# A change to a kernel

A Trainium2 kernel in raw Bass. Each change is traced through the code before it is run; then its result is given, and at the end why.

## The reference

~~~python
import numpy as np
import jax
import jax.numpy as jnp
def _softmax(x, axis=-1):
    return jax.nn.softmax(x, axis=axis)
def _gelu(x):
    return jax.nn.gelu(x, approximate=True)
def _silu(x):
    return jax.nn.silu(x)
def _sigmoid(x):
    return jax.nn.sigmoid(x)
def _layernorm(x, axis=-1, eps=1e-05):
    m = jnp.mean(x, axis=axis, keepdims=True)
    v = jnp.var(x, axis=axis, keepdims=True)
    return (x - m) / jnp.sqrt(v + eps)
def _scatter_add(tgt, idx, src, axis=0):
    return tgt.at[idx].add(src)
def _segment_sum(src, seg, n):
    return jax.ops.segment_sum(src, seg, n)
kernel_name = 'mk_gnn_ffn_d1_gnn_r16_7a6314'
def setup_inputs(seed: int=0):
    np.random.seed(seed)
    _w = jnp.asarray
    def _rec_inputs():
        import jax
        import jax.numpy as jnp
        _gk = jax.random.key(seed)
        x = -0.0003713 + 1 * jax.random.normal(jax.random.fold_in(_gk, 1), (3125, 256), jnp.float32)
        _s = jax.random.randint(jax.random.fold_in(_gk, 2), (50000,), 0, 3125, jnp.int32)
        _d = jax.random.randint(jax.random.fold_in(_gk, 3), (50000,), 0, 3125, jnp.int32)
        _loop = jnp.arange(3125, dtype=jnp.int32)
        src = jnp.concatenate([_s, _d, _loop])
        dst = jnp.concatenate([_d, _s, _loop])
        _o = jnp.argsort(dst, stable=True)
        src = src[_o]
        dst = dst[_o]
        return (x, src, dst)
    x, src, dst = _rec_inputs()
    def _L0_gnn_setup():
        import jax, jax.numpy as jnp
        import numpy as np
        N_NODES = 3125
        N_HYPEREDGES = 3125
        E = 20000
        D = 256
        def _prelu(x, a):
            return jnp.where(x >= 0, x, a * x)
        def _hypergraph_conv(x, hei, W, b, num_nodes, num_edges):
            src = hei[0]
            he = hei[1]
            xw = x @ W.T
            ones = jnp.ones((hei.shape[1],), x.dtype)
            deg_n = jax.ops.segment_sum(ones, src, num_segments=num_nodes)
            deg_e = jax.ops.segment_sum(ones, he, num_segments=num_edges)
            d_inv = jnp.where(deg_n > 0, 1.0 / deg_n, 0.0)
            b_inv = jnp.where(deg_e > 0, 1.0 / deg_e, 0.0)
            edge_feat = b_inv[:, None] * jax.ops.segment_sum(xw[src], he, num_segments=num_edges)
            out = d_inv[:, None] * jax.ops.segment_sum(edge_feat[he], src, num_segments=num_nodes)
            return out + b
        key = jax.random.key(seed)
        ks = jax.random.split(key, 6)
        std = np.sqrt(2.0 / D)
        x = jax.random.normal(ks[0], (N_NODES, D), dtype=jnp.float32)
        hyper_edge_index = jax.random.randint(ks[1], (2, E), 0, N_HYPEREDGES, dtype=jnp.int64)
        W1 = jax.random.normal(ks[2], (D, D), dtype=jnp.float32) * std
        b1 = jnp.zeros((D,), jnp.float32)
        W2 = jax.random.normal(ks[3], (D, D), dtype=jnp.float32) * std
        b2 = jnp.zeros((D,), jnp.float32)
        prelu_a = jnp.asarray(0.25, jnp.float32)
        return {'x': x, 'W1': W1, 'b1': b1, 'W2': W2, 'b2': b2, 'prelu_a': prelu_a, 'hyper_edge_index': hyper_edge_index}
    _L0_gnn_all = _L0_gnn_setup()
    _L0_gnn_in = {k: v for k, v in _L0_gnn_all.items() if k in ('W1', 'b1', 'W2', 'b2', 'prelu_a')}
    del _L0_gnn_all
    def _L0_ffn_setup():
        import jax, jax.numpy as jnp
        import numpy as np
        B, T, D, H, E = (16, 256, 256, 512, 8)
        key = jax.random.key(seed)
        ks = jax.random.split(key, 5)
        x = jax.random.normal(ks[0], (B, T, D), dtype=jnp.float32)
        gate_w = jax.random.normal(ks[1], (D, E), dtype=jnp.float32) * 0.02
        gate_b = jnp.zeros((E,), dtype=jnp.float32)
        W1 = jax.random.normal(ks[2], (E, D, H), dtype=jnp.float32) * 0.02
        b1 = jnp.zeros((E, H), dtype=jnp.float32)
        W2 = jax.random.normal(ks[3], (E, H, D), dtype=jnp.float32) * 0.02
        b2 = jnp.zeros((E, D), dtype=jnp.float32)
        return {'x': x, 'gate_w': gate_w, 'gate_b': gate_b, 'W1': W1, 'b1': b1, 'W2': W2, 'b2': b2}
    _L0_ffn_all = _L0_ffn_setup()
    _L0_ffn_in = {k: v for k, v in _L0_ffn_all.items() if k in ('gate_w', 'gate_b', 'W1', 'b1', 'W2', 'b2')}
    del _L0_ffn_all
    return {'x': x, 'src': src, 'dst': dst, 'L0_gnn_W1': _L0_gnn_in['W1'], 'L0_gnn_b1': _L0_gnn_in['b1'], 'L0_gnn_W2': _L0_gnn_in['W2'], 'L0_gnn_b2': _L0_gnn_in['b2'], 'L0_gnn_prelu_a': _L0_gnn_in['prelu_a'], 'L0_ffn_gate_w': _L0_ffn_in['gate_w'], 'L0_ffn_gate_b': _L0_ffn_in['gate_b'], 'L0_ffn_W1': _L0_ffn_in['W1'], 'L0_ffn_b1': _L0_ffn_in['b1'], 'L0_ffn_W2': _L0_ffn_in['W2'], 'L0_ffn_b2': _L0_ffn_in['b2']}
def reference(x, src, dst, L0_gnn_W1, L0_gnn_b1, L0_gnn_W2, L0_gnn_b2, L0_gnn_prelu_a, L0_ffn_gate_w, L0_ffn_gate_b, L0_ffn_W1, L0_ffn_b1, L0_ffn_W2, L0_ffn_b2):
    import jax
    import jax.numpy as jnp
    def _L0_gnn_ref(x, W1, b1, W2, b2, prelu_a, hyper_edge_index):
        import jax, jax.numpy as jnp
        import numpy as np
        N_NODES = 3125
        N_HYPEREDGES = 3125
        E = 20000
        D = 256
        def _prelu(x, a):
            return jnp.where(x >= 0, x, a * x)
        def _hypergraph_conv(x, hei, W, b, num_nodes, num_edges):
            src = hei[0]
            he = hei[1]
            xw = x @ W.T
            ones = jnp.ones((hei.shape[1],), x.dtype)
            deg_n = jax.ops.segment_sum(ones, src, num_segments=num_nodes)
            deg_e = jax.ops.segment_sum(ones, he, num_segments=num_edges)
            d_inv = jnp.where(deg_n > 0, 1.0 / deg_n, 0.0)
            b_inv = jnp.where(deg_e > 0, 1.0 / deg_e, 0.0)
            edge_feat = b_inv[:, None] * jax.ops.segment_sum(xw[src], he, num_segments=num_edges)
            out = d_inv[:, None] * jax.ops.segment_sum(edge_feat[he], src, num_segments=num_nodes)
            return out + b
        out = _hypergraph_conv(x, hyper_edge_index, W1, b1, N_NODES, N_HYPEREDGES)
        out = _prelu(out, prelu_a)
        out = _hypergraph_conv(out, hyper_edge_index, W2, b2, N_NODES, N_HYPEREDGES)
        out = out + x
        out = _prelu(out, prelu_a)
        return out
    def _L0_ffn_ref(x, gate_w, gate_b, W1, b1, W2, b2):
        import jax, jax.numpy as jnp
        import numpy as np
        B, T, D, H, E = (16, 256, 256, 512, 8)
        Bb, Tt, Dd = x.shape
        Ee = gate_w.shape[1]
        xf = x.reshape(-1, Dd)
        N = xf.shape[0]
        logits = xf @ gate_w + gate_b
        probs = jax.nn.softmax(logits, axis=-1)
        top2_vals, top2_idx = jax.lax.top_k(probs, 2)
        cw = jnp.zeros((N, Ee), dtype=xf.dtype).at[jnp.arange(N)[:, None], top2_idx].add(top2_vals)
        def step(acc, params):
            w1, bb1, w2, bb2, we = params
            h = jax.nn.gelu(xf @ w1 + bb1, approximate=False)
            y = h @ w2 + bb2
            return (acc + we[:, None] * y, None)
        out, _ = jax.lax.scan(step, jnp.zeros_like(xf), (W1, b1, W2, b2, cw.T))
        return out.reshape(Bb, Tt, Dd)
    edge_index = jnp.stack([src, dst])
    x = x + _L0_gnn_ref(_layernorm(x, axis=-1), L0_gnn_W1, L0_gnn_b1, L0_gnn_W2, L0_gnn_b2, L0_gnn_prelu_a, edge_index)
    x = x + _L0_ffn_ref(_layernorm(x, axis=-1)[None], L0_ffn_gate_w, L0_ffn_gate_b, L0_ffn_W1, L0_ffn_b1, L0_ffn_W2, L0_ffn_b2)[0]
    return x
_drawn_inputs = setup_inputs
def setup_inputs(seed=0):
    import zlib
    import numpy as np
    out = dict(_drawn_inputs(seed))
    spreads = {'L0_gnn_b1': (0.0, 0.1),
     'L0_gnn_b2': (0.0, 0.1),
     'L0_ffn_gate_b': (0.0, 0.717),
     'L0_ffn_b1': (0.0, 0.8),
     'L0_ffn_b2': (0.0, 0.522)}
    factors = {'L0_gnn_W1': 5.094, 'L0_ffn_gate_w': 3.339, 'L0_ffn_W1': 4.764, 'L0_ffn_W2': 4.476}
    for name, (base, spread) in spreads.items():
        noise = np.random.default_rng([zlib.crc32(name.encode()), seed]).standard_normal(out[name].shape)
        drawn = base * np.exp(spread * noise) if base else spread * noise
        out[name] = jnp.asarray(drawn.astype(out[name].dtype))
    for name, factor in factors.items():
        out[name] = (out[name] * factor).astype(out[name].dtype)
    return out
~~~

## The kernel

This version passes the check below. Parts that the changes do not touch are left out, as marked.

~~~python
from contextlib import ExitStack
import concourse.bass as bass
from concourse import mybir
ALU = mybir.AluOpType
ACT = mybir.ActivationFunctionType
AX = mybir.AxisListType
F32 = mybir.dt.float32
F16 = mybir.dt.float16
I32 = mybir.dt.int32
U32 = mybir.dt.uint32
P = 128
GROUP = 5
# ... lines 13 to 19 left out
TOP = 2
# ... lines 21 to 23 left out
    def one(self):
        self.n += 1
        return 1
def gnn_moe_kernel(nc, x, src, dst, gW1, gb1, gW2, gb2, prelu_a, gate_w, gate_b, W1, b1, W2, b2, out):
    N, D = x.shape
    E = src.shape[0]
    NE, _, H = W1.shape
    NT = -(-N // P)
    TAIL = N - (NT - 1) * P
    NG = N // GROUP
    NS = NG // STRIP_GROUPS
    SROWS = GROUP * STRIP_GROUPS
    GC = GROUP * NT
    NPAD = NT * P
# ... lines 38 to 48 left out
    TGROUPS = [(0, 7), (7, 6), (13, 6), (19, 6)]
    BLOCKS = [(b, 4) for b in range(0, NT - 5, 4)] + [(NT - 5, 3), (NT - 2, 2)]
    HALVES = [(0, 13), (13, NS)]
    CAP = NPAD
    ETILES = (TOP * N + NE * (P - 1)) // P
    with ExitStack() as ctx:
        def sb(name, shape, dt):
            return ctx.enter_context(nc.sbuf_tensor(name, shape, dt))
        def sig(name):
# ... lines 58 to 68 stand in the diff
        region = sb("region", [P, NE * EW], F16)
        feat = region[:, 0:NT * 2 * D].rearrange("p (a c) -> p a c", c=2 * D)
        strips = region[:, NT * 2 * D:NT * 2 * D + 4 * NPAD].rearrange("p (k n) -> p k n", k=4)
        SPARE = NT * 2 * D + 4 * NPAD
        ef = sb("ef", [P, NS, 2 * D], F16)
        blocks = sb("blocks", [P, 3, 13, 512], F16)
        stT = sb("stT", [P, 2, FB, 512], F32)
        edge_cols = sb("edge_cols", [P, 2, 2, NG], F32)
# ... lines 77 to 82 left out
        part_f = sb("part_f", [P, 1], F32)
        ident_h = sb("ident_h", [P, P], F16)
# ... lines 85 to 119 left out
        e_row = sb("e_row", [P, NE], F32)
# ... lines 121 to 129 left out
        pick = sb("pick", [P, NT, TOP, NE], F32)
        pick_h = sb("pick_h", [P, 4, NE], F16)
        cmps = sb("cmps", [P, 2, 4, NE, NE], F32)
        cmp_a, cmp_b = cmps[:, 0], cmps[:, 1]
# ... lines 134 to 140 stand in the diff
        ssum = sb("ssum", [P, 3], F32)
        sW1, sW2, sH, iW1, iW2 = [sb(n, [P, 1], F32) for n in ("sW1", "sW2", "sH", "iW1", "iW2")]
        tiles_i = sb("tiles_i", [P, NE], I32)
        tiles_f = sb("tiles_f", [P, NE], F32)
        base_f = sb("base_f", [P, NE], F32)
        ends_f = sb("ends_f", [P, NE], F32)
        tcol = sb("tcol", [P, ETILES], F32)
        tile_e = sb("tile_e", [P, ETILES], F32)
# ... lines 149 to 157 stand in the diff
        word_i = flat[:, W5:2 * W5].bitcast(I32)
        place_i = flat[:, 2 * W5:3 * W5].bitcast(I32)
        tile_i = flat[:, 3 * W5:4 * W5].bitcast(I32)
        dest_i = flat[:, 4 * W5:5 * W5].bitcast(I32)
        blk_f = blocks[:, :, :, :].rearrange("p a b c -> p (a b c)").bitcast(F32)
        OH_RING = 4
        OHW = 4 * P * 2 // 2
        ohA, ohQ = [blk_f[:, k * OH_RING * OHW:(k + 1) * OH_RING * OHW].bitcast(F16).rearrange(
            "p (o g c r) -> p o g c r", o=OH_RING, g=4, r=2) for k in range(2)]
        CMP_RING, CMP_ROW = 20, NG + NG % 2
        below = blk_f[:, 0:CMP_RING * CMP_ROW // 2].bitcast(F16).rearrange("p (k g) -> p k g", k=CMP_RING)
        first_word = blk_f[:, 2 * NCHUNK + 3 * EROW + WINDOW:2 * NCHUNK + 3 * EROW + WINDOW + NG]
        first_word_i = flat[:, 0:NG].bitcast(I32)
        src_i = blk_f[:, 2 * NCHUNK:2 * NCHUNK + EROW].bitcast(I32)
        dst_i = blk_f[:, 2 * NCHUNK + EROW:2 * NCHUNK + 2 * EROW].bitcast(I32)
        word_f = blk_f[:, 2 * NCHUNK + 2 * EROW:2 * NCHUNK + 3 * EROW]
# ... lines 174 to 193 stand in the diff
        TRIO = 3
        assert EDGE_COLS % TRIO == 0 and P * EDGE_COLS <= NCHUNK * CHUNK + WINDOW
        g_words, g_place, g_dst, g_all, g_code = [blk_f[:, k * EDGE_COLS:(k + 1) * EDGE_COLS] for k in range(5)]
        g_words_i, g_int = g_words.bitcast(I32), g_code.bitcast(I32)
        G_AT = 5 * EDGE_COLS
        G_OH = NT * SROWS + 1
        g_ohc = blk_f[:, G_AT:G_AT + TRIO * G_OH // 2 + 1].bitcast(F16)
# ... lines 201 to 206 left out
        ps = ctx.enter_context(nc.psum_tensor("ps", [P, 8, 512], F32))
# ... lines 208 to 213 left out
        s_zeros, s_rows_zeroed = sig("zeros_made"), sig("rows_zeroed")
# ... lines 215 to 232 left out
        s_stage = [sig(f"stage_loaded_{b}") for b in range(2)]
        s_restage = [sig(f"stage_loaded_again_{b}") for b in range(2)]
        s_stage_used, s_parts = sig("stage_used"), sig("expert_parts")
        s_b1, s_b1_norm, s_norm_sums, s_norms_summed, s_norm_roots, s_scales = [sig(n) for n in (
            "b1_loaded", "b1_norm", "norm_sums", "norms_summed", "norm_roots", "scales_made")]
        s_ynorm, s_u, s_x_added, s_var2, s_std2 = [sig(n) for n in ("residual_rows", "layer_rows", "x_added", "variances_2", "deviations_2")]
        s_y, s_y_high, s_y_rest = sig("y_rows"), sig("y_high"), sig("y_rest")
        s_y_turned, s_ycol, s_logits, s_logits_out = sig("y_turned"), sig("y_copied"), sig("logits_summed"), sig("logits_copied")
# ... lines 241 to 255 stand in the diff
        TILES = [(b0, b0 + bn) for b0, bn in BLOCKS]
        QUAD_BANKS = (0, 1, 7)
        OUTS = [(a0, min(a0 + 6, NT - 1)) for a0 in range(0, NT - 1, 6)]
# ... lines 259 to 275 left out
        def general_begins(e):
# ... lines 277 to 281 left out
            e.wait_ge(s_rows_zeroed, 16)
# ... lines 283 to 347 left out
        def general_vector(e):
# ... lines 349 to 371 left out
            for s in range(NS):
# ... lines 373 to 401 left out
                else:
                    e.tensor_tensor(dinv[:, :], dinv[:, :], ps[:, 7, 0:NT], ALU.add).then_inc(s_general, 1)
# ... lines 404 to 413 left out
        def sync_program(e):
# ... lines 415 to 426 left out
            e.dma_start(win_dram, bass.AP(tensor=word_dram.tensor, offset=0, ap=[[CHUNK, NCHUNK], [1, WINDOW]])).then_inc(s_windows, 16)
# ... lines 428 to 434 stand in the diff
                e.wait_ge(s_turned_out, len(TGROUPS) * (s + 1))
# ... lines 436 to 450 left out
                    e.dma_start(stage[:, s % 2, :].rearrange("p (b n) -> p b n", b=piece.shape[1]), piece).then_inc(s_stage[s % 2], 16)
# ... lines 452 to 466 stand in the diff
                    h = (layer * NB + bi) * 2 + hi
# ... lines 468 to 472 left out
                    e.dma_start(blocks[0:SROWS, h % 3, 0:s1 - s0, 0:bn * P],
                                dstside_dram.rearrange("s p n -> p s n")[:, s0:s1, b0 * P:(b0 + bn) * P]).then_inc(s_block[h % 3], 16)
        def pool_program(e):
# ... lines 476 to 481 left out
            for t in range(NG // 125):
                e.indirect_dma_start(out=win[0:125, t, :], out_offset=None, in_=win_dram,
                                     in_offset=bass.IndirectOffsetOnAxis(ap=start_u[0:125, t:t + 1], axis=0)).then_inc(s_gathered, 16)
            for a in range(NT):
                e.wait_ge(s_hbuf, a + 1)
                e.wait_ge(s_feat_high, a + 1)
                e.tensor_tensor(feat[:, a, D:2 * D], hbuf[:, a % 4, :], feat[:, a, 0:D], ALU.subtract).then_inc(s_feat, 1)
# ... lines 489 to 503 left out
            e.wait_ge(s_row_ids, 1)
# ... lines 505 to 526 stand in the diff
        def pool_finish(e, bi):
            for a in range(*TILES[bi]):
                e.wait_ge(s_u, a + 1)
                e.tensor_tensor(xt[:, a, :], xt[:, a, :], work[:, a % 4, :], ALU.add).then_inc(s_x_added, 1)
            for a in range(*TILES[bi]):
                e.wait_ge(s_y_high, a + 1)
                e.tensor_tensor(yrow[:, a % 8, D:2 * D], ybuf[:, a % 4, :], yrow[:, a % 8, 0:D], ALU.subtract).then_inc(s_y_rest, 1)
        def pool_split(e, bi):
            n = 2 * H
            for i in range(3 * bi, min(3 * bi + 3, 2 * NE)):
                at = i * 2 * n
                e.wait_ge(s_stage_used, 2 * NE + 2 * i + 2)
                e.tensor_tensor(region[:, at + n:at + 2 * n], stage[:, i % 2, :], region[:, at:at + n], ALU.subtract).then_inc(s_parts, 1)
# ... lines 540 to 542 left out
        def pool_send(e, bi):
            e.wait_ge(s_rows_zeroed, 16)
            e.wait_ge(s_p1, 2 * NS)
            e.wait_ge(s_places, bi + 1)
            for a in range(*TILES[bi]):
                rows = P if a < NT - 1 else TAIL
                e.wait_ge(s_y_rest, a + 1)
                for c in range(TOP):
                    e.indirect_dma_start(out=sent_dram, out_offset=bass.IndirectOffsetOnAxis(ap=node_row_u[0:rows, a, c:c + 1], axis=0),
                                         in_=yrow[0:rows, a % 8, :], in_offset=None).then_inc(s_sent[a % 8], 16)
        def scalar_program(e):
            e.dma_start(xt[:, 0:NT - 1, :], x[0:(NT - 1) * P, :].rearrange("(a q) f -> q a f", q=P)).then_inc(s_x, 16)
            e.wait_ge(s_x_clear, 1)
            e.dma_start(xt[0:TAIL, NT - 1, :], x[(NT - 1) * P:N, :]).then_inc(s_x, 16)
            e.dma_start(gw1[:, :, :], gW1.rearrange("(b p) f -> p b f", p=P)).then_inc(s_weights, 16)
# ... lines 558 to 565 left out
            for s in range(NS):
                if s == 2:
                    scalar_weight_norms(e)
                for qi, (q0, qn) in enumerate(QUADS):
# ... lines 570 to 575 left out
                    e.activation(strip_view[:, q0 * GROUP:(q0 + qn) * GROUP, :], ps[:, QUAD_BANKS[n % 3], 0:qn * GC].rearrange("p (j a) -> p j a", a=NT),
                                 ACT.Copy).then_inc(s_quad, 1)
                    if s == 0:
                        for a in range(NT * qi // NQ, NT * (qi + 1) // NQ):
                            e.wait_ge(s_norm, 1)
                            e.activation(feat[:, a, 0:D], xt[:, a, :], ACT.Identity, bias=nmr_s[:, a:a + 1], scale=rstd_s[:, a:a + 1]).then_inc(s_feat_high, 1)
# ... lines 582 to 619 left out
            e.dma_start(b2rows, b2.rearrange("n d -> (n d)").partition_broadcast(P)).then_inc(s_b2_rows, 16)
            for t in range(ETILES + 2):
                if t < ETILES:
                    b = t % 2
                    e.wait_ge(s_biased, t + 1)
                    e.activation(hid[:, b, :], hid[:, b, :], ACT.Gelu).then_inc(s_gelu, 1)
                if 1 <= t <= ETILES:
                    b = (t - 1) % 2
                    e.wait_ge(s_hidden_turned, t)
# ... lines 629 to 634 stand in the diff
                e.activation(work[:, b, :], gw1[:, b, :], ACT.Square, accum_out=nrm[:, b:b + 1]).then_inc(s_wnorm, 1)
            e.wait_ge(s_wnorm, FB)
            e.activation(nrm[:, :], nrm[:, :], ACT.Sqrt).then_inc(s_wnorm, 1)
        def scalar_turned(e, s, k):
            a0, an = TGROUPS[k]
# ... lines 640 to 646 left out
        def scalar_high(e, s, bank):
            e.wait_ge(s_p1, s + 1)
            e.wait_ge(s_binv, s + 1)
            e.activation(ef[0:SROWS, s, 0:D], ps[0:SROWS, bank, 0:D], ACT.Copy, scale=binv[0:SROWS, s:s + 1]).then_inc(s_high, 1)
        def scalar_block(e, layer, bi):
# ... lines 652 to 656 left out
            for fb in range(FB):
                e.activation(stT[:, n % 2, fb, 0:w], ps[:, 2 * (n % 2) + fb, 0:w], ACT.Copy).then_inc(s_p2_out, 1)
        def scalar_finish(e, bi):
            b0, b1_ = TILES[bi]
# ... lines 661 to 680 left out
        def scalar_gate(e, bi):
            bn = BLOCKS[bi][1]
# ... lines 683 to 696 left out
        def tensor_program(e):
# ... lines 698 to 718 left out
            for s in range(NS):
                if s == 2:
                    tensor_graph_weights(e)
                for qi, (q0, qn) in enumerate(QUADS):
                    n = s * NQ + qi
                    bank = QUAD_BANKS[n % 3]
# ... lines 725 to 740 left out
            for s in range(NS):
                bank = 6 + s % 2
                counts = strips[:, s % 4, 0:NT * SROWS].rearrange("p (a j) -> p a j", j=SROWS)
# ... lines 744 to 778 left out
        def tensor_strip_part(e, s, k):
            counts = strips[:, s % 2, 0:NT * SROWS].rearrange("p (a j) -> p a j", j=SROWS)
            if k == 0:
                e.wait_ge(s_quad, NQ * (s + 1))
            if k < len(TGROUPS):
                a0, an = TGROUPS[k]
# ... lines 785 to 853 left out
        def tensor_logits(e, bi):
            b0, b1_ = TILES[bi]
# ... lines 856 to 877 left out
        def tensor_ranks(e, bi):
            bank = 6 + bi % 2
# ... lines 880 to 883 left out
            e.matmul(ps[:, bank, 256:256 + n], tri_h[:, :], ph, start=True, stop=True)
            e.matmul(ps[:, bank, 320:320 + n], ones_sq[:, :], ph, start=True, stop=True).then_inc(s_ranked, 1)
        def tensor_experts(e):
# ... lines 887 to 897 stand in the diff
                offset[t] = e.value_load(off_w[0:1, t:t + 1], min_val=0, max_val=(NE - 1) * EW)
# ... lines 899 to 902 left out
                for i, (xp, wp, fb) in enumerate(terms):
                    ins = e.matmul(ps[:, b, :], xcol[:, b, (xp * FB + fb) * P:(xp * FB + fb + 1) * P],
                                   region[:, bass.ds(offset[t] + (wp * FB + fb) * H, H)], start=i == 0, stop=i == len(terms) - 1)
# ... lines 906 to 914 left out
            def result(t):
# ... lines 916 to 918 left out
                if t >= 2:
                    e.wait_ge(s_result_out, t - 1)
# ... lines 921 to 937 left out
        def vector_program(e):
            v = Tally()
            def settle():
                e.wait_ge(vstep, v.n)
# ... lines 942 to 1049 left out
            vector_logits(e, NB - 1, v)
            vector_gate(e, NB - 1, v, settle)
# ... lines 1052 to 1068 stand in the diff
            settle()
            e.tensor_scalar(place_i[0:125, :], word_i[0:125, :], P - 1, None, ALU.bitwise_and).then_inc(vstep, v.one())
# ... lines 1071 to 1080 left out
            e.tensor_tensor(code_f[0:125, :], code_f[0:125, :], tile_i[0:125, :], ALU.add).then_inc(vstep, v.one())
            settle()
            e.tensor_scalar(code_f[0:125, :], code_f[0:125, :], -1.0, float(P - 1), ALU.max, ALU.min).then_inc(s_codes, 1)
# ... lines 1084 to 1180 left out
        def vector_second_layer(e, bi, v, settle):
            b0, b1_ = TILES[bi]
# ... lines 1183 to 1214 left out
        def vector_logits(e, bi, v):
            b0, b1_ = TILES[bi]
# ... lines 1217 to 1219 left out
        def vector_gate(e, bi, v, settle):
            b0, bn = BLOCKS[bi]
            shp3, shp4 = [P, bn, NE], [P, bn, NE, NE]
            p3, c3, r3, l3 = pr[:, 0:bn, :], cw[:, 0:bn, :], rank[:, 0:bn, :], place[:, 0:bn, :]
            ca, cb = cmp_a[:, 0:bn], cmp_b[:, 0:bn]
# ... lines 1225 to 1252 left out
            if b0 + bn == NT:
                e.tensor_scalar(rank[:, bn - 1, :], rank[:, bn - 1, :], valid[:, 0:1], None, ALU.mult).then_inc(vstep, v.one())
# ... lines 1255 to 1257 left out
            e.tensor_copy(pick_h[:, 0:bn, :], r3).then_inc(s_picked, 1)
            e.tensor_tensor(c3, p3, r3, ALU.mult)
            e.tensor_tensor(ca, r3.rearrange("p a (o k) -> p a o k", o=1).broadcast_to(shp4), low, ALU.mult).then_inc(vstep, v.one())
            settle()
            e.tensor_reduce(l3, ca, AX.X, ALU.add).then_inc(vstep, v.one())
            settle()
            e.tensor_tensor(pick[:, b0:b0 + bn, 1, :], l3, r3, ALU.mult).then_inc(vstep, v.one())
            settle()
            e.tensor_tensor(pick[:, b0:b0 + bn, 0, :], r3, pick[:, b0:b0 + bn, 1, :], ALU.subtract).then_inc(vstep, v.one())
        def vector_places(e, bi, v, settle):
            b0, bn = BLOCKS[bi]
            bank = 6 + bi % 2
            c3, l3, cb = cw[:, 0:bn, :], place[:, 0:bn, :], cmp_b[:, 0:bn]
            shp3 = [P, bn, NE]
            n = bn * NE
            e.wait_ge(s_ranked, bi + 1)
            for k in range(bn):
                settle()
                e.tensor_tensor(runs[:, b0 + k + 1, :], ps[:, bank, 320 + k * NE:320 + (k + 1) * NE], runs[:, b0 + k, :], ALU.add).then_inc(vstep, v.one())
            settle()
            e.tensor_tensor(l3, ps[:, bank, 256:256 + n].rearrange("p (a k) -> p a k", k=NE), runs[:, b0:b0 + bn, :], ALU.add).then_inc(s_ranks_out, 1)
# ... lines 1279 to 1289 stand in the diff
            def along(ap, n):
                return ap.rearrange("p (o k) -> p o k", o=1).broadcast_to([P, n, NE])
            e.wait_ge(s_places, NB)
            settle()
            e.tensor_scalar(tiles_f[:, :], runs[:, NT, :], float(P - 1), None, ALU.add).then_inc(vstep, v.one())
# ... lines 1295 to 1301 left out
            e.tensor_tensor(cmp_a[:, 0], lower[:, :, :], along(tiles_f[:, :], NE), ALU.mult).then_inc(vstep, v.one())
            settle()
            e.tensor_reduce(base_f[:, :], cmp_a[:, 0], AX.X, ALU.add).then_inc(vstep, v.one())
            settle()
            e.tensor_tensor(ends_f[:, :], base_f[:, :], tiles_f[:, :], ALU.add).then_inc(vstep, v.one())
            over = tile_cmp[:, 0]
            e.wait_ge(s_p2, 4 * NB)
            settle()
            e.tensor_tensor(over, tcol[:, :].rearrange("p (t o) -> p t o", o=1).broadcast_to([P, ETILES, NE]), along(ends_f[:, :], ETILES), ALU.is_ge).then_inc(vstep, v.one())
            settle()
            e.tensor_reduce(tile_e[:, :], over, AX.X, ALU.add).then_inc(vstep, v.one())
            e.tensor_tensor(tile_cmp[:, 1], over, along(tiles_f[:, :], ETILES), ALU.mult).then_inc(vstep, v.one())
            settle()
            e.tensor_reduce(tile_b[:, :], tile_cmp[:, 1], AX.X, ALU.add).then_inc(vstep, v.one())
# ... lines 1316 to 1343 stand in the diff
                bank = bank_h(6)[:, (t % 2) * 2 * D:(t % 2 + 1) * 2 * D]
                e.wait_ge(s_rows_turned, t + 1)
# ... lines 1346 to 1360 stand in the diff
                e.wait_ge(s_hidden_high, t + 1)
                e.scalar_tensor_tensor(out=hcol[:, b, 1, :], in0=ps[:, 2 + b, :], scalar=sH[:, 0:1], in1=hcol[:, b, 0, :],
                                       op0=ALU.mult, op1=ALU.subtract).then_inc(s_hidden_rest, 1)
            def result(t):
                e.wait_ge(s_result, t + 1)
# ... lines 1366 to 1381 stand in the diff
                    result(t - 2)
        ctx.enter_context(nc.allow_non_contiguous_dma(reason="bias columns, a few kilobytes"))
# ... lines 1384 to 1411 left out
        args.append(nc.dram_tensor(name, a.shape, mybir.dt.from_np(a.dtype), kind="ExternalInput").ap())
# ... lines 1413 to 1416 left out
~~~

## The check

Each version is built for the chip and then run in the instruction-level simulator with its race detector on. The run must end, and the outputs must be finite and agree with the reference within bounds. A version can fail by a data race, a semaphore race, a deadlock, NaN or inf, wrong values, a read of memory that it has not written, or a refusal by the build. The simulator fills memory that was never written with NaN and refuses most reads of bytes that still belong to an earlier tile.

## Change 1, to the kernel above

~~~diff
--- before.py
+++ after.py
@@ -58,11 +58,12 @@
             return ctx.enter_context(nc.semaphore(name))
         word_dram = nc.dram_tensor("edge_words", [NCHUNK * CHUNK + WINDOW], F32, kind="Internal").ap()
         win_dram = nc.dram_tensor("windows", [NCHUNK, WINDOW], F32, kind="Internal").ap()
-        shared_dram = nc.dram_tensor("counts_src_side_then_rows", [NE * CAP * 2 * D], F16, kind="Internal").ap()
+        SENT = 2 * D + 2 * NE + 2
+        shared_dram = nc.dram_tensor("counts_src_side_then_rows", [NE * CAP * SENT], F16, kind="Internal").ap()
         COUNTS = NS * P * NT * SROWS
         srcside_dram = shared_dram[0:COUNTS].rearrange("(s p n) -> s p n", s=NS, p=P)
-        sent_dram = shared_dram.rearrange("(r c) -> r c", c=2 * D)
-        expert_out_dram = nc.dram_tensor("expert_rows", [ETILES * P, D], F32, kind="Internal").ap()
+        sent_dram = shared_dram.rearrange("(r c) -> r c", c=SENT)
+        acc_dram = nc.dram_tensor("rows_summed", [N + P, D], F32, kind="Internal").ap()
         dstside_dram = nc.dram_tensor("counts_dst_side", [NS, SROWS, NPAD], F16, kind="Internal").ap()
         xt = sb("xt", [P, NT, D], F32)
         EW = 2 * FB * H + 2 * HB * D
@@ -134,7 +135,6 @@
         iota_i = cmps[:, 0, 0:2, :, :].rearrange("p a b c -> p (a b c)").bitcast(I32)
         logit_acc = sb("logit_acc", [P, 4, NE], F32)
         runs = sb("runs", [P, NT + 1, NE], F32)
-        wgt = sb("wgt", [P, NT, TOP], F32)
         node_row = sb("node_row", [P, NT, TOP], F32)
         node_row_u = sb("node_row_u", [P, NT, TOP], U32)
         sumsq = sb("sumsq", [P, 2 * NE + 1], F32)
@@ -149,9 +149,11 @@
         tile_b = sb("tile_b", [P, ETILES], F32)
         row_u = sb("row_u", [P, ETILES], U32)
         off_w = sb("off_w", [P, ETILES], I32)
-        off_b = sb("off_b", [P, ETILES], I32)
+        off_e = sb("off_e", [P, ETILES], I32)
         cols_flat = edge_cols[:, :, :, :].rearrange("p a b c -> p (a b c)")
-        yrow = cols_flat[:, 0:8 * D].bitcast(F16).rearrange("p (k c) -> p k c", k=8)
+        yrow = cols_flat[:, 0:4 * SENT].bitcast(F16).rearrange("p (k c) -> p k c", k=8)
+        row_cw = cols_flat[:, 0:4 * SENT].rearrange("p (k c) -> p k c", k=8)[:, :, D:D + NE]
+        row_node = cols_flat[:, 0:4 * SENT].bitcast(I32).rearrange("p (k c) -> p k c", k=8)[:, :, D + NE:D + NE + 1]
         flat = ef[:, :, :].rearrange("p a b -> p (a b)").bitcast(F32)
         W5 = (NG // 125) * WINDOW
         win = flat[:, 0:W5].rearrange("p (t w) -> p t w", w=WINDOW)
@@ -174,20 +176,29 @@
         spare_f = region[:, SPARE:].bitcast(F32)
         gw1 = spare_f[:, 0:FB * D].rearrange("p (b d) -> p b d", b=FB)
         gw2 = spare_f[:, FB * D:2 * FB * D].rearrange("p (b d) -> p b d", b=FB)
-        ZW = 971
+        ZW = 1115
+        zero_rows = blk_f[:, 6272 + 2 * ETILES * NE:6272 + 2 * ETILES * NE + D]
         zeros = region[:, SPARE + 4 * FB * D:SPARE + 4 * FB * D + ZW]
         pad_row = blk_f[0:1, 2 * NCHUNK + 3 * EROW:2 * NCHUNK + 3 * EROW + WINDOW]
         b1rows = flat[:, 0:NE * H]
         hid = flat[:, NE * H:NE * H + 2 * H].rearrange("p (k n) -> p k n", k=2)
         yo = flat[:, NE * H + 2 * H:NE * H + 2 * H + 4 * D].rearrange("p (k n) -> p k n", k=4)
         blk_h = blk_f.bitcast(F16)
-        xg = blk_h[:, 0:8 * D].rearrange("p (k n) -> p k n", k=4)
+        GOT, AHEAD = 8, 6
+        xg_f = blk_f[:, 4096:4096 + GOT * SENT // 2].rearrange("p (k n) -> p k n", k=GOT)
+        xg = blk_h[:, 8192:8192 + GOT * SENT].rearrange("p (k n) -> p k n", k=GOT)
+        xg_cw = xg_f[:, :, D:D + NE]
+        xg_node = xg_f.bitcast(I32)[:, :, D + NE:D + NE + 1]
         xcol = blk_h[:, 8 * D:12 * D].rearrange("p (k n) -> p k n", k=2)
         hcol = blk_h[:, 12 * D:12 * D + 4 * H].rearrange("p (k q n) -> p k q n", k=2, q=2)
-        back = blk_f[:, 4096:4096 + 8 * D].rearrange("p (k n) -> p k n", k=8)
-        tile_cmp = blk_f[:, 6144:6144 + 2 * ETILES * NE].rearrange("p (q t k) -> p q t k", q=2, k=NE)
-        wide = blk_f[:, 7168:7168 + NT * TOP]
+        tile_cmp = blk_f[:, 6272:6272 + 2 * ETILES * NE].rearrange("p (q t k) -> p q t k", q=2, k=NE)
         b2rows = blk_f[:, 7424:7424 + NE * D]
+        REST = 7424 + NE * D
+        node_low, node_top = blk_f[:, REST:REST + ETILES], blk_f[:, REST + ETILES:REST + 2 * ETILES]
+        row_w = blk_f[:, REST + 2 * ETILES:REST + 2 * ETILES + 8]
+        row_to = blk_f[:, REST + 2 * ETILES + 8:REST + 2 * ETILES + 16].bitcast(U32)
+        spare_row = blk_f[:, REST + 2 * ETILES + 16:REST + 2 * ETILES + 17]
+        in_tile = blk_f[:, REST + 3 * ETILES:REST + 4 * ETILES]
         code_f = flat[:, 0:W5]
         place_f = stT[:, :, :, :].rearrange("p a b c -> p (a b c)")[:, 0:W5]
         EDGE_COLS = -(-NCHUNK * CHUNK // P)
@@ -241,15 +252,14 @@
         s_shifted, s_exp, s_picked = sig("logits_shifted"), sig("exponentials"), sig("experts_picked")
         s_ranked, s_ranks_out, s_places = sig("ranks_summed"), sig("ranks_read"), sig("places_made")
         s_sent = [sig(f"rows_sent_{b}") for b in range(8)]
-        s_offsets, s_row_ids, s_back_ids = sig("offsets_made"), sig("row_ids_made"), sig("back_ids_made")
+        s_offsets, s_row_ids, s_bounds = sig("offsets_made"), sig("row_ids_made"), sig("row_bounds_made")
         s_b1_rows, s_b2_rows = sig("b1_rows_loaded"), sig("b2_rows_loaded")
-        s_rows = [sig(f"rows_in_{b}") for b in range(4)]
+        s_rows = [sig(f"rows_in_{b}") for b in range(GOT)]
         s_rows_turned, s_rows_out, s_hidden, s_biased, s_gelu, s_hidden_turned, s_hidden_high, s_hidden_rest, s_result, s_result_out = [sig(n) for n in (
             "rows_turned", "rows_turned_copied", "hidden_summed", "hidden_biased", "hidden_gelu", "hidden_turned",
             "hidden_high", "hidden_rest", "expert_summed", "expert_copied")]
-        s_expert_stored = [sig(f"expert_stored_{b}") for b in range(4)]
-        s_back = [sig(f"rows_back_{b}") for b in range(8)]
-        s_done, s_out = sig("rows_added"), sig("out_stored")
+        s_row_meta, s_weighted = sig("row_meta_taken"), sig("result_weighted")
+        s_acc, s_added, s_out = sig("sums_begun"), sig("rows_added"), sig("out_stored")
         vstep = sig("vector_step")
         NQ = len(QUADS)
         NB = len(BLOCKS)
@@ -428,7 +438,7 @@
             e.wait_ge(s_zeros, 1)
             e.wait_ge(s_gathered, 16 * (NG // 125))
             e.dma_start(shared_dram[COUNTS:].rearrange("(p k c) -> p k c", p=P, c=ZW),
-                        zeros.rearrange("p (o c) -> p o c", o=1).broadcast_to([P, (NE * CAP * 2 * D - COUNTS) // P // ZW, ZW])).then_inc(s_rows_zeroed, 16)
+                        zeros.rearrange("p (o c) -> p o c", o=1).broadcast_to([P, (NE * CAP * SENT - COUNTS) // P // ZW, ZW])).then_inc(s_rows_zeroed, 16)
             for s in range(NS):
                 e.wait_ge(s_quad, NQ * (s + 1))
                 e.dma_start(srcside_dram[s], strips[:, s % 2, 0:NT * SROWS]).then_inc(s_src_stored[s % 2], 16)
@@ -452,15 +462,17 @@
             sync_blocks(e, 1)
             e.wait_ge(s_p2, 4 * NB)
             e.dma_start(b1rows, b1.rearrange("n h -> (n h)").partition_broadcast(P)).then_inc(s_b1_rows, 16)
-            for t in range(ETILES):
-                e.wait_ge(s_result_out, t + 1)
-                e.dma_start(expert_out_dram[t * P:(t + 1) * P, :], yo[:, t % 4, :]).then_inc(s_expert_stored[t % 4], 16)
+            e.wait_ge(s_offsets, 1)
+            e.dma_start(acc_dram[N:N + P, :], zero_rows).then_inc(s_acc, 16)
             for a0, a1 in OUTS:
-                e.wait_ge(s_done, TOP * a1)
-                e.dma_start(out[a0 * P:a1 * P, :].rearrange("(a q) f -> q a f", q=P), xt[:, a0:a1, :]).then_inc(s_out, 16)
-            e.wait_ge(s_done, TOP * NT)
-            e.dma_start(out[(NT - 1) * P:N, :], xt[0:TAIL, NT - 1, :]).then_inc(s_out, 16)
-            e.wait_ge(s_out, 16 * (len(OUTS) + 1))
+                e.wait_ge(s_x_added, a1)
+                e.dma_start(acc_dram[a0 * P:a1 * P, :].rearrange("(a q) f -> q a f", q=P), xt[:, a0:a1, :]).then_inc(s_acc, 16)
+            e.wait_ge(s_x_added, NT)
+            e.dma_start(acc_dram[(NT - 1) * P:N, :], xt[0:TAIL, NT - 1, :]).then_inc(s_acc, 16)
+            e.wait_ge(s_added, 16 * ETILES)
+            e.dma_start(out.rearrange("n f -> (n f)").rearrange("(p m) -> p m", p=P),
+                        acc_dram[0:N, :].rearrange("n f -> (n f)").rearrange("(p m) -> p m", p=P)).then_inc(s_out, 16)
+            e.wait_ge(s_out, 16)
         def sync_blocks(e, layer):
             for bi, (b0, bn) in enumerate(BLOCKS):
                 for hi, (s0, s1) in enumerate(HALVES):
@@ -505,22 +517,24 @@
             e.wait_ge(s_p2, 4 * NB)
             for b in range(8):
                 e.wait_ge(s_sent[b], 16 * TOP * len(range(b, NT, 8)))
+            for t in range(AHEAD):
+                pool_gather(e, t)
+            e.wait_ge(s_acc, 16 * (len(OUTS) + 2))
             for t in range(ETILES):
-                if t >= 4:
-                    e.wait_ge(s_rows_turned, t - 3)
-                e.indirect_dma_start(out=xg[:, t % 4, :], out_offset=None, in_=sent_dram,
-                                     in_offset=bass.IndirectOffsetOnAxis(ap=row_u[:, t:t + 1], axis=0)).then_inc(s_rows[t % 4], 16)
-            for b in range(4):
-                e.wait_ge(s_expert_stored[b], 16 * len(range(b, ETILES, 4)))
-            e.wait_ge(s_back_ids, 1)
-            for a in range(NT):
-                rows = P if a < NT - 1 else TAIL
-                for c in range(TOP):
-                    n = a * TOP + c
-                    if n >= 8:
-                        e.wait_ge(s_done, n - 7)
-                    e.indirect_dma_start(out=back[0:rows, n % 8, :], out_offset=None, in_=expert_out_dram,
-                                         in_offset=bass.IndirectOffsetOnAxis(ap=node_row_u[0:rows, a, c:c + 1], axis=0)).then_inc(s_back[n % 8], 16)
+                if t + AHEAD < ETILES:
+                    pool_gather(e, t + AHEAD)
+                e.wait_ge(s_weighted, t + 1)
+                if t >= 1:
+                    e.wait_ge(s_added, 16 * t)
+                e.indirect_dma_start(out=acc_dram, out_offset=bass.IndirectOffsetOnAxis(ap=row_to[:, t % 8:t % 8 + 1], axis=0),
+                                     in_=yo[:, t % 4, :], in_offset=None, compute_op=ALU.add).then_inc(s_added, 16)
+            e.wait_ge(s_added, 16 * ETILES)
+        def pool_gather(e, t):
+            if t >= GOT:
+                e.wait_ge(s_rows_turned, t - GOT + 1)
+                e.wait_ge(s_row_meta, t - GOT + 1)
+            e.indirect_dma_start(out=xg[:, t % GOT, :], out_offset=None, in_=sent_dram,
+                                 in_offset=bass.IndirectOffsetOnAxis(ap=row_u[:, t:t + 1], axis=0)).then_inc(s_rows[t % GOT], 16)
         def pool_stage(e, i):
             piece = (W2 if i % 2 else W1)[i // 2].rearrange("(b p) n -> p b n", p=P)
             e.dma_start(stage[:, i % 2, :].rearrange("p (b n) -> p b n", b=piece.shape[1]), piece).then_inc(s_restage[i % 2], 16)
@@ -629,6 +643,9 @@
                     if t >= 3:
                         e.wait_ge(s_result, t - 2)
                     e.activation(hcol[:, b, 0, :], ps[:, 2 + b, :], ACT.Copy, scale=sH[:, 0:1]).then_inc(s_hidden_high, 1)
+                if t >= 2:
+                    e.wait_ge(s_result_out, t - 1)
+                    e.activation(yo[:, (t - 2) % 4, :], yo[:, (t - 2) % 4, :], ACT.Copy, scale=row_w[:, (t - 2) % 8:(t - 2) % 8 + 1]).then_inc(s_weighted, 1)
         def scalar_weight_norms(e):
             e.wait_ge(s_weights, 112)
             for b in range(FB):
@@ -887,11 +904,11 @@
             offset = {}
             def turn_rows(t):
                 bank = bank_h(6)[:, (t % 2) * 2 * D:(t % 2 + 1) * 2 * D]
-                e.wait_ge(s_rows[t % 4], 16 * (t // 4 + 1))
+                e.wait_ge(s_rows[t % GOT], 16 * (t // GOT + 1))
                 if t >= 2:
                     e.wait_ge(s_rows_out, t - 1)
                 for k in range(2 * FB):
-                    ins = e.transpose(bank[:, k * P:(k + 1) * P], xg[:, t % 4, k * P:(k + 1) * P], ident_h[:, :])
+                    ins = e.transpose(bank[:, k * P:(k + 1) * P], xg[:, t % GOT, k * P:(k + 1) * P], ident_h[:, :])
                 ins.then_inc(s_rows_turned, 1)
             def hidden(t):
                 b = t % 2
@@ -1052,17 +1069,6 @@
             vector_places(e, NB - 1, v, settle)
             vector_dispatch(e, v, settle)
             vector_experts(e)
-            for a in range(NT):
-                rows = P if a < NT - 1 else TAIL
-                for c in range(TOP):
-                    n = a * TOP + c
-                    e.wait_ge(s_back[n % 8], 16 * (n // 8 + 1))
-                    if c == 0:
-                        e.wait_ge(s_x_added, a + 1)
-                    else:
-                        e.wait_ge(s_done, n)
-                    e.scalar_tensor_tensor(out=xt[0:rows, a, :], in0=back[0:rows, n % 8, :], scalar=wgt[0:rows, a, c:c + 1], in1=xt[0:rows, a, :],
-                                           op0=ALU.mult, op1=ALU.add).then_inc(s_done, 1)
         def vector_codes(e, v, settle):
             e.wait_ge(s_gathered, 16 * (NG // 125))
             e.tensor_copy(word_i[0:125, :], win[0:125, :, :].rearrange("p t w -> p (t w)")).then_inc(vstep, v.one())
@@ -1279,11 +1285,15 @@
             e.wait_ge(s_ranks_out, bi + 1)
             e.tensor_tensor(l3, l3, e_row[:, :].rearrange("p (o k) -> p o k", o=1).broadcast_to(shp3), ALU.add).then_inc(vstep, v.one())
             for c in range(TOP):
-                for values, to in ((l3, node_row), (c3, wgt)):
-                    settle()
-                    e.tensor_tensor(cb[:, :, 0, :], pick[:, b0:b0 + bn, c, :], values, ALU.mult).then_inc(vstep, v.one())
-                    settle()
-                    e.tensor_reduce(to[:, b0:b0 + bn, c], cb[:, :, 0, :], AX.X, ALU.add).then_inc(vstep, v.one())
+                settle()
+                e.tensor_tensor(cb[:, :, 0, :], pick[:, b0:b0 + bn, c, :], l3, ALU.mult).then_inc(vstep, v.one())
+                settle()
+                e.tensor_reduce(node_row[:, b0:b0 + bn, c], cb[:, :, 0, :], AX.X, ALU.add).then_inc(vstep, v.one())
+            for a in range(b0, b0 + bn):
+                if a >= 8:
+                    e.wait_ge(s_sent[a % 8], 16 * TOP * (a // 8))
+                e.tensor_copy(row_cw[:, a % 8, :], c3[:, a - b0, :])
+                e.tensor_scalar(row_node[:, a % 8, :], part_f[:, :], float(a * P), None, ALU.add)
             settle()
             e.tensor_copy(node_row_u[:, b0:b0 + bn, :], node_row[:, b0:b0 + bn, :]).then_inc(s_places, 1)
         def vector_dispatch(e, v, settle):
@@ -1316,28 +1326,32 @@
             e.tensor_scalar(tile_e[:, :], tile_e[:, :], float(NE - 1), None, ALU.min).then_inc(vstep, v.one())
             settle()
             e.tensor_scalar(off_w[:, :], tile_e[:, :], float(EW), None, ALU.mult)
-            e.tensor_scalar(off_b[:, :], tile_e[:, :], float(D), None, ALU.mult).then_inc(s_offsets, 1)
+            e.memset(zero_rows, 0.0)
+            e.tensor_copy(off_e[:, :], tile_e[:, :]).then_inc(s_offsets, 1)
             e.tensor_tensor(tile_b[:, :], tcol[:, :], tile_b[:, :], ALU.subtract).then_inc(vstep, v.one())
             settle()
-            e.tensor_scalar(tile_b[:, :], tile_b[:, :], float(P), None, ALU.mult).then_inc(vstep, v.one())
-            settle()
-            e.scalar_tensor_tensor(out=tile_b[:, :], in0=tile_e[:, :], scalar=float(CAP), in1=tile_b[:, :], op0=ALU.mult, op1=ALU.add).then_inc(vstep, v.one())
+            e.tensor_scalar(in_tile, tile_b[:, :], float(P), None, ALU.mult).then_inc(vstep, v.one())
+            settle()
+            e.scalar_tensor_tensor(out=tile_b[:, :], in0=tile_e[:, :], scalar=float(CAP), in1=in_tile, op0=ALU.mult, op1=ALU.add).then_inc(vstep, v.one())
             settle()
             e.tensor_scalar(tile_b[:, :], tile_b[:, :], float(NE * CAP - P), part_f[:, 0:1], ALU.min, ALU.add).then_inc(vstep, v.one())
             settle()
             e.tensor_copy(row_u[:, :], tile_b[:, :]).then_inc(s_row_ids, 1)
-            e.scalar_tensor_tensor(out=ends_f[:, :], in0=base_f[:, :], scalar=float(P), in1=e_row[:, :], op0=ALU.mult, op1=ALU.subtract).then_inc(vstep, v.one())
-            pick_flat = pick[:, :, :, :].rearrange("p a c k -> p (a c) k")
-            settle()
-            e.tensor_tensor(pick_flat, pick_flat, along(ends_f[:, :], NT * TOP), ALU.mult).then_inc(vstep, v.one())
-            settle()
-            e.tensor_reduce(wide, pick_flat, AX.X, ALU.add).then_inc(vstep, v.one())
-            settle()
-            e.tensor_tensor(node_row[:, :, :], node_row[:, :, :], wide.rearrange("p (a c) -> p a c", c=TOP), ALU.add).then_inc(vstep, v.one())
-            for b in range(8):
-                e.wait_ge(s_sent[b], 16 * TOP * len(range(b, NT, 8)))
-            settle()
-            e.tensor_copy(node_row_u[:, :, :], node_row[:, :, :]).then_inc(s_back_ids, 1)
+            counts = runs[:, NT, :]
+            e.tensor_tensor(ends_f[:, 0:NE - 1], counts[:, 1:NE], counts[:, 0:NE - 1], ALU.subtract)
+            e.tensor_scalar(ends_f[:, NE - 1:NE], counts[:, NE - 1:NE], -1.0, None, ALU.mult)
+            e.tensor_scalar(spare_row, part_f[:, :], float(N), None, ALU.add).then_inc(vstep, v.one())
+            settle()
+            e.tensor_tensor(tile_cmp[:, 1], over, along(ends_f[:, :], ETILES), ALU.mult).then_inc(vstep, v.one())
+            settle()
+            e.tensor_reduce(node_top, tile_cmp[:, 1], AX.X, ALU.add).then_inc(vstep, v.one())
+            settle()
+            e.scalar_tensor_tensor(out=node_top, in0=node_top, scalar=counts[:, 0:1], in1=in_tile, op0=ALU.add, op1=ALU.subtract).then_inc(vstep, v.one())
+            settle()
+            e.tensor_scalar(node_low, node_top, part_f[:, 0:1], spare_row, ALU.is_le, ALU.mult)
+            e.tensor_scalar(node_top, node_top, part_f[:, 0:1], float(N - 1), ALU.is_gt, ALU.mult).then_inc(vstep, v.one())
+            settle()
+            e.tensor_tensor(node_top, node_top, node_low, ALU.add).then_inc(s_bounds, 1)
         def vector_experts(e):
             offset = {}
             def columns(t):
@@ -1346,15 +1360,22 @@
                 if t >= 2:
                     e.wait_ge(s_hidden, t - 1)
                 e.tensor_copy(xcol[:, t % 2, :], bank).then_inc(s_rows_out, 1)
+            def meta(t):
+                offset[t] = e.value_load(off_e[0:1, t:t + 1], min_val=0, max_val=NE - 1)
+                e.wait_ge(s_rows[t % GOT], 16 * (t // GOT + 1))
+                if t >= 8:
+                    e.wait_ge(s_added, 16 * (t - 7))
+                e.tensor_copy(row_w[:, t % 8:t % 8 + 1], xg_cw[:, t % GOT, bass.ds(offset[t], 1)])
+                e.scalar_tensor_tensor(out=row_to[:, t % 8:t % 8 + 1], in0=xg_node[:, t % GOT, :], scalar=node_low[:, t:t + 1], in1=node_top[:, t:t + 1],
+                                       op0=ALU.max, op1=ALU.min).then_inc(s_row_meta, 1)
             def biased(t):
                 b = t % 2
-                offset[t] = e.value_load(off_b[0:1, t:t + 1], min_val=0, max_val=(NE - 1) * D)
                 e.wait_ge(s_hidden, t + 1)
                 if t == 0:
                     e.wait_ge(s_b1_rows, 16)
                 if t >= 2:
                     e.wait_ge(s_hidden_turned, t - 1)
-                e.scalar_tensor_tensor(out=hid[:, b, :], in0=ps[:, b, :], scalar=iW1[:, 0:1], in1=b1rows[:, bass.ds(offset[t] * (H // D), H)],
+                e.scalar_tensor_tensor(out=hid[:, b, :], in0=ps[:, b, :], scalar=iW1[:, 0:1], in1=b1rows[:, bass.ds(offset[t] * H, H)],
                                        op0=ALU.mult, op1=ALU.add).then_inc(s_biased, 1)
             def rest(t):
                 b = t % 2
@@ -1366,16 +1387,18 @@
                 if t == 0:
                     e.wait_ge(s_b2_rows, 16)
                 if t >= 4:
-                    e.wait_ge(s_expert_stored[t % 4], 16 * (t // 4))
-                e.scalar_tensor_tensor(out=yo[:, t % 4, :], in0=ps[:, 4 + t % 2, 0:D], scalar=iW2[:, 0:1], in1=b2rows[:, bass.ds(offset[t], D)],
+                    e.wait_ge(s_added, 16 * (t - 3))
+                e.scalar_tensor_tensor(out=yo[:, t % 4, :], in0=ps[:, 4 + t % 2, 0:D], scalar=iW2[:, 0:1], in1=b2rows[:, bass.ds(offset[t] * D, D)],
                                        op0=ALU.mult, op1=ALU.add).then_inc(s_result_out, 1)
-            e.wait_ge(s_offsets, 1)
+            e.wait_ge(s_bounds, 1)
             columns(0)
+            meta(0)
             for t in range(ETILES + 2):
                 if t < ETILES:
                     biased(t)
                 if t + 1 < ETILES:
                     columns(t + 1)
+                    meta(t + 1)
                 if 1 <= t <= ETILES:
                     rest(t - 1)
                 if t >= 2:
~~~

### Trace

1. The diff in order.
 - `shared_dram` grows to `NE*CAP*SENT`. `acc_dram` replaces `expert_out_dram`.
 - `wgt` is gone, and `off_b` becomes `off_e`.
 - `yrow` is widened, with views `row_cw` and `row_node`.
 - `ZW` becomes 1115. `zero_rows`, an 8-slot `xg`, a moved `tile_cmp` and small arrays after `b2rows` appear.
 - Semaphores: `s_expert_stored`, `s_back`, `s_back_ids` and `s_done` go. `s_bounds`, `s_row_meta`, `s_weighted`, `s_acc` and `s_added` come.
 - Sync fills `acc_dram`, then copies it to `out`.
 - Pool gathers ahead and scatter-adds.
 - Scalar weights `yo` in place.
 - Tensor uses `t % GOT`.
 - Vector drops its final adds, writes row metadata, computes bounds and adds `meta(t)`.

2. DRAM sizes. NT=25, TAIL=53, CAP=3200, and SENT=512+16+2=530. HALVES and the 125-row layout fit NS=25 and SROWS=125, so COUNTS=25*128*25*125=10,000,000. The total is 8*3200*530=13,568,000. The remainder of 3,568,000 divided by 128 is 27,875, which is 25*1115. The fill is exact, so every element holds counts or zero. `zeros` ends at 25600+2048+1115=28763, under 32768.

3. SBUF map. ETILES=7266//128=56.
 - `xg_f` covers 4096 to 6216.
 - `tile_cmp` covers 6272 to 7168, and `zero_rows` 7168 to 7424.
 - `b2rows` runs to 9472, the two node arrays to 9584, and `row_w`, `row_to` and `spare_row` to 9601.
 - `in_tile` covers 9640 to 9696. `blk_f` has 9984 floats.

 Does the early gather hit `tile_cmp[:, 1]`, which is rewritten after `s_row_ids`? That half starts at 6720, above 6216, so they are disjoint. `hcol` ends at float 2560. `yrow` takes 2120 of the 2500 floats of `edge_cols`. The new vector writes into `blk_f` follow `e.wait_ge(s_p2, 4 * NB)`.

4. Row metadata. `row_cw` is floats 256..263 and `row_node` is float 264, that is halves 512..529, beyond the pool write `D:2 * D`. They carry no increment; `node_row_u` follows with `then_inc(s_places, 1)`. The Trainium skill gives VectorE a strict FIFO queue and fires engine-attached updates at completion, so the later completion covers them. `pool_send` waits for `s_places`. Reuse at a=8 waits `s_sent[0]>=32`, and at a=24 waits 96, which are all earlier sends of that slot.

5. Can that wait deadlock? Places for tile a need its logits, and scalar copies the columns for those only after it writes row a into slot a%8. That slot cannot be refilled correctly before tile a-8 is sent. The deciding waits on the scalar row write are left out. No printed line makes the sends of a-8 depend on places of a.

6. Bounds. `over` sums differences of counts. For expert 3 the sum is counts[3]-counts[0], and adding `counts[:, 0:1]` gives counts[3]. For a tile past the end the sum reaches -counts[0], giving 0. Subtracting `in_tile` leaves the rows remaining. If remaining<=p then low=N+p and top=N+p; otherwise low=0 and top=N-1. An unused row holding count bits therefore goes to its own spare row N+p, and `acc_dram` has N+P rows. `settle()` separates each read from its write, and `in_tile` survives until used. The in-place `node_top` write comes right after its reader, with no `settle()` between.

7. Are the indices of one scatter unique? A tile belongs to one expert and a node appears once per expert. Spare indices differ by partition. This satisfies the skill's rule on repeated scatter indices. The read-modify-write hazard between scatters is met by `e.wait_ge(s_added, 16 * t)` before scatter t.

8. Start of the sums. `OUTS` has 4 entries: (0,6), (6,12), (12,18), (18,24). `s_acc` receives 1+4+1=6 increments, and pool waits 16*(4+2)=96. `zero_rows` is memset before the `s_offsets` increment in FIFO order. `s_x_added` waits cover each slice of `xt`. The final copy is 800000=128*6250 and waits `s_added` 896; its order after the fills passes through pool's `s_acc` wait.

9. Slots.
 - Gather 8 waits turned>=1 and meta>=1, so both readers of slot 0 are done. `s_rows[0]` then goes 16 to 32 after both waits for 16.
 - `meta(8)` waits added>=16: scatter 0 has read `row_to`, and scatter 0 waited `s_weighted`, so scalar has read `row_w`.
 - `result(4)` waits added>=16, which frees `yo` slot 0. `result(55)` waits 832, scatter 51, also slot 3.

10. Progress around the ring. At vector trip t=20, `meta(21)` needs gather 21 and scatter 13. Gather 21 is in pool trip 15, after scatter 14, which needs weighted 15. Scalar can supply this since results through 17 are issued by then. `result(18)` needs scatter 14; pool trip 14 gathers 20 first, needing turned and meta of 12. No cycle. At the end, pool skips gathers from t=50. Scalar's trips 56 and 57 weight tiles 54 and 55, matching pool's last waits.

11. Start of `vector_experts`: `s_bounds` follows `s_offsets` in FIFO order, so `off_e` is complete for `value_load`. `offset*H` peaks at 3584+512=4096, the width of `b1rows`, and `offset*D` peaks at 1792+256=2048. `offset[t]` is set in `meta(t)` before `biased(t)` and `result(t)`.

12. Operands. The two pointer scalars of each `tensor_scalar` are both F32. `xg_node` is I32 converted to fp32, and 3252 is exact. Accumulating DMA is issued from GpSimd, as the skill requires. In-place activation with a `[P,1]` scale is legal.

13. Does NaN appear? The weight's fp32 bits travel as F16, and some low halves have the pattern of an F16 NaN or inf. The copy has equal dtypes, and the transposes read only halves 0..511. `row_w` reads them back as F32. Unused rows made of small positive counts give finite floats (16 is 0x4C00, about 3e7 as a top half) and land in spare rows. Only a checker applied to F16 DMA data would object; no printed line decides that.

14. Weighing. Sizes, slots and waits close. The riskiest new access is the serial scatter-add into `acc_dram`, closed by `e.wait_ge(s_added, 16 * t)` and `e.wait_ge(s_acc, ...)`. The residual doubt is the F32 bits moved as F16. The forecast is a pass.

Verdict before the run: it passes the check (chance of passing: 77 in 100).

### Result

The version produced NaN or inf.

~~~text
NonfiniteError: edge_cols has 9 nan elements, 0.013266509433962265%
~~~

## Trying a fix

Step 13 found it. The message's 9 elements at 0.013266% make 67840 = 128 * 530: one full send of `yrow`, inside `edge_cols`, read as F16. The F32 weights in `row_cw` supply the NaN halves. With the rows moved under these F16 views, the weight must travel as finite F16 values, which also covers the gather.

~~~diff
--- before.py
+++ after.py
@@ -153,5 +153,5 @@
         cols_flat = edge_cols[:, :, :, :].rearrange("p a b c -> p (a b c)")
         yrow = cols_flat[:, 0:4 * SENT].bitcast(F16).rearrange("p (k c) -> p k c", k=8)
-        row_cw = cols_flat[:, 0:4 * SENT].rearrange("p (k c) -> p k c", k=8)[:, :, D:D + NE]
+        row_cw = yrow[:, :, 2 * D:2 * D + 2 * NE].rearrange("p k (e q) -> p k e q", q=2)
         row_node = cols_flat[:, 0:4 * SENT].bitcast(I32).rearrange("p (k c) -> p k c", k=8)[:, :, D + NE:D + NE + 1]
         flat = ef[:, :, :].rearrange("p a b -> p (a b)").bitcast(F32)
@@ -188,5 +188,5 @@
         xg_f = blk_f[:, 4096:4096 + GOT * SENT // 2].rearrange("p (k n) -> p k n", k=GOT)
         xg = blk_h[:, 8192:8192 + GOT * SENT].rearrange("p (k n) -> p k n", k=GOT)
-        xg_cw = xg_f[:, :, D:D + NE]
+        xg_cw = xg[:, :, 2 * D:2 * D + 2 * NE]
         xg_node = xg_f.bitcast(I32)[:, :, D + NE:D + NE + 1]
         xcol = blk_h[:, 8 * D:12 * D].rearrange("p (k n) -> p k n", k=2)
@@ -1293,6 +1293,8 @@
                 if a >= 8:
                     e.wait_ge(s_sent[a % 8], 16 * TOP * (a // 8))
-                e.tensor_copy(row_cw[:, a % 8, :], c3[:, a - b0, :])
+                e.tensor_copy(row_cw[:, a % 8, :, 0], c3[:, a - b0, :]).then_inc(vstep, v.one())
                 e.tensor_scalar(row_node[:, a % 8, :], part_f[:, :], float(a * P), None, ALU.add)
+                settle()
+                e.tensor_tensor(row_cw[:, a % 8, :, 1], c3[:, a - b0, :], row_cw[:, a % 8, :, 0], ALU.subtract).then_inc(vstep, v.one())
             settle()
             e.tensor_copy(node_row_u[:, b0:b0 + bn, :], node_row[:, b0:b0 + bn, :]).then_inc(s_places, 1)
@@ -1366,5 +1368,5 @@
                 if t >= 8:
                     e.wait_ge(s_added, 16 * (t - 7))
-                e.tensor_copy(row_w[:, t % 8:t % 8 + 1], xg_cw[:, t % GOT, bass.ds(offset[t], 1)])
+                e.tensor_reduce(row_w[:, t % 8:t % 8 + 1], xg_cw[:, t % GOT:t % GOT + 1, bass.ds(offset[t] * 2, 2)], AX.X, ALU.add)
                 e.scalar_tensor_tensor(out=row_to[:, t % 8:t % 8 + 1], in0=xg_node[:, t % GOT, :], scalar=node_low[:, t:t + 1], in1=node_top[:, t:t + 1],
                                        op0=ALU.max, op1=ALU.min).then_inc(s_row_meta, 1)
~~~

Each weight becomes an F16 part and an F16 remainder in the same 16 halves, both finite, and `meta` adds the pair in fp32. Node numbers up to 3124 are finite as halves too. The row stays 530 wide. `settle()` orders the remainder after its first part. The risks are the register-held slice of two elements in `tensor_reduce`, and races in the new gather and scatter ring that the NaN hid. Chance of passing: 77 in 100.

The patched version passed the check.

The pass confirms that no access now trips the finite check and that weights sent as F16 pairs stay within the bounds. It does not test the hunks alone, and the patched version was not run on a chip. The patch only quiets the check: the first version's bits would be moved and read back as the same fp32 weights. It gives up exact fp32 weights, since the remainder is rounded to F16, and adds per row tile one vector instruction, two increments and one `settle()`. That `settle()` and the first increment order the remainder's read of the first part.

## Why change 1 failed

The rule: the simulator tests a DMA's data under the dtype of the operand's view. `edge_cols` is allocated as F32, and one send read as F32 would count 128 * 265 = 33920 elements; the message's 67840 is the count of the F16 view. Before the change the weights stayed in the F32 array `wgt`, and `yrow` held true F16 values. The Trainium skill makes a DMA a memcpy by default and a cast only where the dtypes differ; both sides were F16, so by that page a chip moves the bits unchanged.

On a chip. Only the checker objects to this; by the code and the pages no harm to the result on a chip follows (not run).

The trace in hindsight. Step 13 reached the place, and step 14 kept it only as a residual doubt. Step 13 wrote that "no printed line decides" whether a checker objects, and took equal dtypes and an F32 read-back as enough. The stated check, however, lists NaN or inf as a failure of its own beside wrong values, and `yrow` carries `.bitcast(F16)` over all SENT halves. Counting would have settled the odds: two nonzero weights per row over 128 rows give 256 low halves with nearly arbitrary bits, and 1 in 32 has all exponent bits set, so about 8 hits per full tile. Nearly every run would meet one at the first send. Step 14 then named the serial scatter-add as the riskiest access, although the F16 view of F32 bits was the new access with near-certain bad patterns.

Step 5 closed on the absence of a printed dependence, which shows nothing; the patched version keeps that wait, and its pass supports the outcome, not the argument. The sizes in steps 2 and 3, the `s_acc` total in step 8 and the slot waits in step 9 hold on a recount.

To carry over. When a change packs F32 or integer words into a buffer that a DMA moves under an F16 view, count how many halves can have all exponent bits set, because this simulator tests the moved data as the view's dtype even in a pure copy.
